# A change to a kernel

A Trainium2 kernel in raw Bass. Each change is traced through the code before it is run; then its result is given, and at the end why.

## The inputs

From the reference program:

~~~python
kernel_name = 'mk_xattn_ffn_d2_seqx_r8_0dfbd4'
~~~

The reference program's inputs, by name, type and shape:

~~~text
x: float32 [4, 256, 256]
ctx_2048: float32 [4, 256, 256]
L0_ffn_router_w: float32 [32, 256]
L0_ffn_router_b: float32 [32]
L0_ffn_gate_w: float32 [32, 192, 256]
L0_ffn_up_w: float32 [32, 192, 256]
L0_ffn_down_w: float32 [32, 256, 192]
L0_ffn_shared_gate_w: float32 [192, 256]
L0_ffn_shared_up_w: float32 [192, 256]
L0_ffn_shared_down_w: float32 [256, 192]
L1_xattn_gamma: float32 []
L1_ffn_gate_w: float32 [8, 256]
L1_ffn_w1: float32 [8, 176, 256]
L1_ffn_w2: float32 [8, 176, 256]
L1_ffn_w3: float32 [8, 256, 176]
L1_ffn_sw1: float32 [352, 256]
L1_ffn_sw2: float32 [352, 256]
L1_ffn_sw3: float32 [256, 352]
~~~

## The kernel

This version passes the check below. Parts that the changes do not touch are left out, as marked.

~~~python
from contextlib import ExitStack
import numpy as np
import concourse.bass as bass
from concourse import mybir
ALU = mybir.AluOpType
ACT = mybir.ActivationFunctionType
AX = mybir.AxisListType
F32 = mybir.dt.float32
F16 = mybir.dt.float16
BF16 = mybir.dt.bfloat16
I32 = mybir.dt.int32
U32 = mybir.dt.uint32
P = 128
BLOCK = 64
# ... lines 15 to 21 left out
HEAD = 32
class Moe:
    def __init__(self, name, E, K, half, shared, n_tok):
        self.name, self.E, self.K, self.J, self.S = name, E, K, half, shared
        most = (n_tok * K + BLOCK * E - 1) // BLOCK
        self.tiles = -(-most // 2)
# ... lines 28 to 30 left out
def mk_xattn_ffn(nc, x, ctx, ctxT, router_w0, router_b0, w_gu0, w_dn0, gamma, router_w1, w_gu1, w_dn1, out):
    NT, _, H = x.shape
    C = H // P
    n_tok = NT * P
    NB = ctx.shape[0]
    HPT = P // HEAD
    nheads = NT * HPT
    SCALE = float(HEAD) ** -0.5
    L0 = Moe("m0", router_w0.shape[2], 4, w_dn0.shape[0], 1, n_tok)
    L1 = Moe("m1", router_w1.shape[2], 2, w_dn1.shape[0], 2, n_tok)
    for L in (L0, L1):
        L.stride = L.gu + 2 * H
    with ExitStack() as es:
        def sb(name, shape, dt=F32):
            return es.enter_context(nc.sbuf_tensor(name, shape, dt))
        def sem(name):
            return es.enter_context(nc.semaphore(name))
        bank = [es.enter_context(nc.psum_tensor(f"bank{i}", [P, 512], F32)) for i in range(8)]
        W_COLS = (L0.S + L0.E) * L0.stride
        arena = sb("arena", [P, W_COLS])
        x_sb = sb("x_sb", [P, NT, H])
# ... lines 52 to 59 stand in the diff
        iota_e = sb("iota_e", [P, L0.E])
        thr = sb("thr", [P, n_tok // BLOCK])
        tokid = sb("tokid", [P, NT])
        gamma_sb = sb("gamma_sb", [P, 1])
        rw0 = sb("rw0", [P, C, L0.E])
        rb0 = sb("rb0", [P, L0.E])
# ... lines 66 to 88 left out
        def routed(name, shape_of, dt=F32, rows=P):
            flat = sb(name, [rows, max(int(np.prod(shape_of(L))) for L in (L0, L1))], dt)
            for L in (L0, L1):
                shape = shape_of(L)
                v = flat[:, 0:int(np.prod(shape))]
                small[L.name][name] = v.rearrange("p (t k) -> p t k", t=shape[0]) if len(shape) == 2 else v
        routed("lg", lambda L: (NT, L.E))
        routed("m16", lambda L: (NT, L.E), BF16)
        for n in ("top", "idxf"):
            routed(n, lambda L: (NT, 8))
        routed("idx", lambda L: (NT, 8), U32)
        for n, dt in (("rw", F32), ("slotf", F32), ("tf", F32), ("pf", F32), ("sloti", I32), ("ti", I32), ("pi", I32),
                      ("back", U32)):
            routed(n, lambda L: (NT, L.K), dt)
        for n in ("s1", "s2"):
            routed(n, lambda L: (NT,))
# ... lines 105 to 111 stand in the diff
        routed("te", lambda L: (L.blocks,), rows=1)
        routed("etab", lambda L: (L.blocks,), I32, rows=1)
        nm = sb("att_nm", [P, 4, 2])
        def part(at, cols):
            return arena[:, at:at + cols], at + cols
        LATE = 4
        late0 = (W_COLS // L0.stride - LATE) * L0.stride
        at = late0
        v_c, at = part(at, NB * C * H)
        c_c, at = part(at, NB * C * H)
        wq, at = part(at, NB * C * H // 2)
# ... lines 123 to 132 left out
        for L, at in ((L0, late0), (L1, L1_SCRATCH_AT)):
# ... lines 134 to 140 left out
            at = max(at, at0)
# ... lines 142 to 152 left out
        at = 0
        _, at = part(at, (L1.S + L1.E) * L1.stride)
        vT, at = part(at, NB * C * H)
        vT = vT.rearrange("p (b k n) -> p b k n", b=NB, k=C)
        k_sb, at = part(at, NT * H)
        k_sb = k_sb.rearrange("p (t n) -> p t n", t=NT)
        pr_sb, at = part(at, 4 * 2 * H)
# ... lines 160 to 166 stand in the diff
        assert at1 <= (L0.S + 3 * EARLY) * L0.stride
        back_rows = {}
        at = BACK_AT
        for L in (L0, L1):
            r, _ = part(at, NT * L.K * H)
            back_rows[L.name] = r.rearrange("p (t k h) -> p t k h", t=NT, k=L.K)
# ... lines 173 to 175 left out
        batch_in = [sem(f"batch_in{b}") for b in range(NB)]
        ctxT_in = sem("ctxT_in")
        kv_in = [sem(f"kv_in{b}") for b in range(NB)]
        q_ready = sem("q_ready")
        small_in = sem("small_in")
        w_shared, w_early, w_late, w1_in = sem("w_shared"), sem("w_early"), sem("w_late"), sem("w1_in")
        consts = sem("consts")
        dve_step = sem("dve_step")
        pool_step = sem("pool_step")
# ... lines 185 to 196 stand in the diff
            m = {n: sem(f"{L.name}_{n}") for n in (
                "xn_ready xn_stored rt_T rt_Tsb logits exp_in exp_out onehots t_done xT_copied gu_second dn_second g_done "
                "sg_ready h_ready ht_done hT_copied d_done y_copied ").split()}
            m["xg_in"] = [sem(f"{L.name}_xg_in{i}") for i in range(BUFS)]
            m["y_stored"] = [sem(f"{L.name}_y_stored{i}") for i in range(BUFS)]
            m["early"] = {n: sem(f"{L.name}_early_{n}") for n in
                          "g_done evacuated h_ready ht_done hT_copied d_done y_copied added".split()}
            m["after"] = {n: sem(f"{L.name}_after_{n}") for n in
                          "g_done evacuated h_ready ht_done hT_copied d_done added".split()}
            m.update(routed_once, nth=1 if L is L0 else 2)
            if L is L0:
                m["rows_in"] = [sem(f"{L.name}_rows_in{i}") for i in range(3)]
# ... lines 209 to 225 stand in the diff
        def inverse_deviation(engine, link, tiles, scale):
            a, b = tiles[0], tiles[-1] + 1
            h, r, w = ve[:, a:b], rstd[:, a:b], nt[:, a:b]
            link(engine.tensor_scalar(h, mv[:, a:b, 1], LN_EPS, -0.5 / scale ** 2, ALU.add, ALU.mult))
            link(engine.tensor_scalar(r.bitcast(I32), h.bitcast(I32), -0.5, float(0x5F3759DF - 2 ** 30 - 2 ** 22),
                                      ALU.mult, ALU.add))
            for _ in range(3):
                link(engine.tensor_tensor(w, h, r, ALU.mult))
                link(engine.tensor_tensor(w, w, r, ALU.mult))
                if engine is nc.vector:
                    link(engine.scalar_tensor_tensor(out=r, in0=w, scalar=1.5, in1=r, op0=ALU.add, op1=ALU.mult))
# ... lines 237 to 243 stand in the diff
                sp.dma_start(x_sb[:, t:t + 2, :], x[t:t + 2].rearrange("t p h -> p t h")).then_inc(batch_in[t // 2], 16)
            n0 = L0.S + L0.E
            def experts(L, a, b, w_gu, w_dn, done):
                w = arena[:, a * L.stride:b * L.stride].rearrange("p (e c) -> p e c", c=L.stride)
                sp.dma_start(w[:, :, 0:L.gu], w_gu[:, a:b, :]).then_inc(done, 16)
# ... lines 249 to 255 stand in the diff
                sp.wait_ge(m["t_done"], s - BUFS + 1)
                sp.dma_start(xg[:, s % BUFS, :], xn_d[L.name][t * P:(t + 1) * P, :]).then_inc(m["rows_in"][s % BUFS], 16)
            def store_tiles(L):
                m = M[L.name]
                for s in range(L.tiles):
                    sp.wait_ge(m["y_copied"], s + 1)
                    sp.dma_start(ys_d[L.name][s * P:(s + 1) * P, :], ysb[:, s % BUFS, :]).then_inc(m["y_stored"][s % BUFS], 16)
                    if L.tiles - BUFS < s + 1 <= L.tiles - BUFS + len(last_work[L.name]):
                        shared_rows(L, s + BUFS)
                    if L is L0 and kv_free <= s + 1 < kv_free + 2 * NB:
                        b, second_half = divmod(s + 1 - kv_free, 2)
                        if second_half:
                            sp.dma_start(vT[:, b], ctxT[b].rearrange("(k p) n -> p k n", p=P)).then_inc(kv_in[b], 16)
# ... lines 269 to 271 left out
                for b in range(BUFS):
                    sp.wait_ge(m["y_stored"][b], 16 * (L.tiles // BUFS))
            sp.wait_ge(ctxT_in, 16)
            experts(L0, 0, L0.S, w_gu0, w_dn0, w_shared)
            for i, a in enumerate(range(L0.S, n0 - LATE, EARLY)):
                if i == 2:
                    sp.wait_ge(xq_ready, 2)
# ... lines 279 to 281 left out
            sp.wait_ge(M["m0"]["t_done"], 1)
            experts(L0, n0 - LATE, n0 - last, w_gu0, w_dn0, w_late)
            sp.wait_ge(M["m0"]["early"]["g_done"], n_early["m0"])
            sp.wait_ge(M["m0"]["after"]["g_done"], n_mid["m0"])
            experts(L0, n0 - last, n0, w_gu0, w_dn0, w_late)
            store_tiles(L0)
            sp.wait_ge(M["m0"]["d_done"], L0.tiles + len(last_work["m0"]))
            for k in range(2):
                sp.wait_ge(*returned(L0, NT - 1, L0.K - 2 + k))
# ... lines 291 to 295 left out
            for t in range(NT):
                sp.wait_ge(out_ready, t + 1)
                sp.dma_start(out[t], x_sb[:, t, :]).then_inc(stored, 16)
            sp.wait_ge(stored, 16 * NT)
        @block.gpsimd
        def _(pool):
            step = [0]
            def link(ins):
                step[0] += 1
                ins.then_inc(pool_step, 1)
                pool.wait_ge(pool_step, step[0])
# ... lines 307 to 329 left out
            pool.wait_ge(stats_ready, 1)
            inverse_deviation(nc.gpsimd, link, range(h), 1.0)
            link(nc.gpsimd.tensor_tensor(nmr[:, 0:h], mv[:, 0:h, 0], rstd[:, 0:h], ALU.mult))
            nc.gpsimd.tensor_scalar(nmr[:, 0:h], nmr[:, 0:h], -1.0, None, ALU.mult).then_inc(ln_ready, 1)
            def early_shared(L):
                q, work = M[L.name]["early"], early_work[L.name]
                for n in range(len(work) + 1):
                    if n < len(work):
                        pool.wait_ge(q["evacuated"], n + 1)
                        if n >= 2:
                            pool.wait_ge(q["ht_done"], n - 1)
                        nc.gpsimd.tensor_tensor(hh[:, n % 2, 0:2 * L.J], sg[:, n % 2, 0:2 * L.J], up[:, n % 2, 0:2 * L.J],
                                                ALU.mult).then_inc(q["h_ready"], 1)
                    if n >= 1:
                        t = work[n - 1][1]
                        pool.wait_ge(q["y_copied"], n)
                        nc.gpsimd.tensor_tensor(x_sb[:, t, :], x_sb[:, t, :], ysb[:, (n - 1) % 2, :],
                                                ALU.add).then_inc(q["added"], 1)
            def gathers(L):
# ... lines 349 to 351 left out
                for s in range(L.tiles):
                    b = s % BUFS
                    if s >= BUFS:
                        pool.wait_ge(m["t_done"], s - BUFS + 1)
# ... lines 356 to 384 stand in the diff
            gather_back(L1)
        @block.scalar
        def _(act):
# ... lines 388 to 390 left out
            act.dma_start(rb0[:], router_b0.to_broadcast([P, L0.E])).then_inc(small_in, 16)
            act.dma_start(rw1[:], router_w1).then_inc(small_in, 16)
            act.dma_start(gamma_sb[:], gamma.to_broadcast([P, 1])).then_inc(small_in, 16)
            def normalise(t, done):
                nc.scalar.activation(xn[:, t, :], x_sb[:, t, :], ACT.Identity, bias=nmr[:, t:t + 1],
                                     scale=rstd[:, t:t + 1]).then_inc(done, 1)
# ... lines 397 to 415 left out
            def early_shared(L, start=0, end=None):
                q, J2, N = M[L.name]["early"], 2 * L.J, len(early_work[L.name])
                for n in range(start, N + 1 if end is None else end):
                    if n >= 1:
                        hT_out(L, q, n - 1)
                    if n < N:
                        act.wait_ge(q["g_done"], n + 1)
                        if n >= 2:
                            act.wait_ge(q["h_ready"], n - 1)
                        nc.scalar.activation(sg[:, n % 2, 0:J2], bank[4 + n % 2][:, 0:J2], ACT.Silu)
                        nc.scalar.activation(up[:, n % 2, 0:J2], bank[4 + n % 2][:, J2:2 * J2],
                                             ACT.Copy).then_inc(q["evacuated"], 1)
                    if L is L0 and n == 0:
                        act.wait_ge(M["m0"]["exp_in"], 1)
                        nc.scalar.activation(small["m0"]["rw"][:], small["m0"]["rw"][:],
                                             ACT.Exp).then_inc(M["m0"]["exp_out"], 1)
                    if n >= 1:
                        act.wait_ge(q["d_done"], n)
                        if n >= 3:
                            act.wait_ge(q["added"], n - 2)
                        nc.scalar.activation(ysb[:, (n - 1) % 2, :], bank[7][:, 0:H], ACT.Copy).then_inc(q["y_copied"], 1)
# ... lines 437 to 447 left out
            def tiles(L):
                m, d = M[L.name], small[L.name]
                top = (L.S + L.E - 1) * L.stride
# ... lines 451 to 484 left out
            early_shared(L0)
            after_shared(L0, 0, n_mid["m0"])
            act.wait_ge(w_early, 32 * -(-(L0.E - LATE) // EARLY))
            tiles(L0)
            def softmax_exp(g):
# ... lines 490 to 516 stand in the diff
            act.wait_ge(M["m1"]["exp_in"], 2)
            for n in ("rw", "lg"):
                nc.scalar.activation(small["m1"][n][:], small["m1"][n][:], ACT.Exp).then_inc(M["m1"]["exp_out"], 1)
            after_shared(L1, n_mid["m1"], len(after_work["m1"]))
        @block.vector
        def _(dve):
            step = [0]
            def link(ins):
                step[0] += 1
                ins.then_inc(dve_step, 1)
                dve.wait_ge(dve_step, step[0])
            V = nc.vector
            def statistics(tiles, arrived=None):
                for t in tiles:
                    if arrived is not None and t % 2 == 0:
                        dve.wait_ge(arrived[t // 2], 16)
                    ins = V.bn_stats(st[:, t, :], x_sb[:, t, :])
                link(ins)
                for t in tiles:
                    ins = V.bn_aggr(mv[:, t, :], st[:, t, :])
                return ins
            def normalise(tiles, done=None):
                for t in tiles:
                    ins = V.tensor_scalar(xn[:, t, :], x_sb[:, t, :], mv[:, t, 0:1], rstd[:, t:t + 1],
                                          ALU.subtract, ALU.mult)
                    if done is not None:
                        ins.then_inc(done, 1)
                return ins
            def layernorm(tiles, done=None):
                link(statistics(tiles))
                inverse_deviation(V, link, tiles, 1.0)
                return normalise(tiles, done)
# ... lines 549 to 554 left out
            V.tensor_reduce(amc[:], ctx16, AX.X, ALU.max, apply_absolute_value=True).then_inc(amc_ready, 1)
# ... lines 556 to 559 left out
            V.tensor_scalar(diag[0:16, :], ident[0:16, 0:16], col16[0:16, :], None, ALU.mult).then_inc(diag_ready, 1)
            def negated_means(a, b, done):
                V.scalar_tensor_tensor(out=nmr[:, a:b], in0=mv[:, a:b, 0], scalar=-1.0, in1=rstd[:, a:b],
                                       op0=ALU.mult, op1=ALU.mult).then_inc(done, 1)
# ... lines 564 to 590 left out
            for t in range(NT):
# ... lines 592 to 600 left out
                if t == NT // 2:
                    dve.wait_ge(x1_ready, NT // 2)
                    statistics(range(NT // 2)).then_inc(stats_ready, 1)
            dve.wait_ge(x1_ready, NT)
# ... lines 605 to 629 stand in the diff
                    V.tensor_tensor(d["lg"][:], d["lg"][:], d["top"][:, :, 0:1].broadcast_to([P, NT, E]),
                                    ALU.subtract).then_inc(m["exp_in"], 1)
                dve.wait_ge(m["counts"], m["nth"])
# ... lines 633 to 639 stand in the diff
                                ALU.is_ge).then_inc(m["cmp"], 1)
                link(V.tensor_scalar(d["startb"][:], bank[3][:, 16:16 + E], float(BLOCK), None, ALU.mult))
                link(V.tensor_tensor(r["base"], bank[2][:, 0:NT * E].rearrange("p (t e) -> p t e", t=NT),
                                     d["startb"][:].unsqueeze(1).broadcast_to([P, NT, E]), ALU.add))
                link(V.tensor_tensor(r["pr"], r["oh"], r["base"].unsqueeze(2).broadcast_to([P, NT, K, E]), ALU.mult))
                link(V.tensor_reduce(d["slotf"][:], r["pr"], AX.X, ALU.add))
# ... lines 646 to 654 left out
                for t in range(NT):
                    w = r["til1"][:, t * K:(t + 1) * K, :]
                    V.tensor_scalar(w, w, tokid[:, t:t + 1], None, ALU.mult)
                    for k in range(K):
                        V.tensor_scalar(r["pos1"][:, t * K + k, :], iota16[:], d["pf"][:, t, k:k + 1], None,
                                        ALU.is_equal).then_inc(m["onehots"], 1)
                dve.wait_ge(m["owner"], m["nth"])
                link(V.tensor_scalar(d["te"][:], bank[1][0:1, 0:L.blocks], float(E - 1), None, ALU.min))
                V.tensor_scalar(d["etab"][:], d["te"][:], float(L.S), float(L.stride), ALU.add,
                                ALU.mult).then_inc(m["table_e"], 1)
                dve.wait_ge(m["tokens"], m["nth"])
                V.tensor_copy(d["tab"][:], bank[0][:, 0:L.tiles]).then_inc(m["table"], 1)
            def after_shared(L, a, b, last=False):
                q, J2, work = M[L.name]["after"], 2 * L.J, after_work[L.name]
                for n in range(a, b + 1):
                    if n < b:
# ... lines 671 to 673 left out
                        V.tensor_tensor(hh[:, n % 2, 0:J2], sg[:, n % 2, 0:J2], bank[4 + n % 2][:, J2:2 * J2],
                                        ALU.mult).then_inc(q["h_ready"], 1)
                    if n > a:
                        t = work[n - 1][1]
                        dve.wait_ge(q["d_done"], n)
                        V.tensor_tensor(x_sb[:, t, :], x_sb[:, t, :], bank[7][:, 0:H], ALU.add).then_inc(q["added"], 1)
# ... lines 680 to 682 left out
            def tiles(L, between=None):
                m, d = M[L.name], small[L.name]
                J2 = 2 * L.J
                top = (L.S + L.E - 1) * L.stride
# ... lines 687 to 699 left out
                def y_copy(s):
                    dve.wait_ge(m["d_done"], s + 1)
                    if s >= L.tiles:
                        t = last_work[L.name][s - L.tiles][1]
                        V.tensor_tensor(x_sb[:, t, :], x_sb[:, t, :], bank[6 + s % 2][:, 0:H],
                                        ALU.add).then_inc(m["y_copied"], 1)
# ... lines 706 to 712 left out
                dve.wait_ge(m["early"]["added"], n_early[L.name])
                every_tile = L.tiles + len(last_work[L.name])
                for s in range(every_tile):
# ... lines 716 to 720 left out
                    V.tensor_tensor(hh[:, s % 2, 0:J2], sg[:, s % 2, 0:J2], bank[2 + s % 2][:, J2:2 * J2],
                                    ALU.mult).then_inc(m["h_ready"], 1)
# ... lines 723 to 730 left out
            def combine(L, t, ready):
                m, d, rows = M[L.name], small[L.name], back_rows[L.name]
# ... lines 733 to 746 left out
            def routed_shares():
                d = small["m0"]
                dve.wait_ge(M["m0"]["exp_out"], 1)
# ... lines 750 to 753 left out
            end = L0.tiles + len(last_work["m0"])
            dve.wait_ge(small_in, 64)
            dve.wait_ge(M["m0"]["early"]["added"], n_early["m0"])
            dve.wait_ge(M["m0"]["after"]["added"], n_mid["m0"])
            tiles(L0, {1: routed_shares})
            def head_max(g):
                dve.wait_ge(s_done, g + 1)
                if g >= 4:
# ... lines 762 to 784 stand in the diff
            head_max(0)
            head_max(1)
# ... lines 787 to 815 stand in the diff
            tiles(L1)
            dve.wait_ge(M["m1"]["early"]["added"], n_early["m1"])
            d = small["m1"]
            dve.wait_ge(M["m1"]["exp_out"], 2)
            link(V.tensor_reduce(d["s2"][:], d["lg"][:], AX.X, ALU.add))
            link(V.reciprocal(d["s2"][:], d["s2"][:]))
# ... lines 822 to 824 left out
        def _(pe):
            T = nc.tensor
            pe.wait_ge(consts, 8)
            pe.wait_ge(amc_ready, 1)
            T.transpose(bank[2][0:16, 0:P], amc[:], ident[:]).then_inc(amcT_done, 1)
            pe.wait_ge(diag_ready, 1)
            T.matmul(bank[3][:, 0:16], ones32[0:16, :], diag[0:16, :], start=True, stop=True).then_inc(amb_done, 1)
# ... lines 832 to 846 left out
            def shared_steps(L, part, a, b, start, end):
                q = M[L.name][part]
                work = (early_work if part == "early" else after_work)[L.name]
                J2 = 2 * L.J
                for n in range(start, end):
                    if n > a:
                        pe.wait_ge(q["h_ready"], n)
                        if n >= 2:
                            pe.wait_ge(q["hT_copied"], n - 1)
                        for h in range(2):
                            ins = T.transpose(bank[6][0:L.J, h * P:(h + 1) * P], hh[:, (n - 1) % 2, h * L.J:(h + 1) * L.J],
                                              ident[:])
                        ins.then_inc(q["ht_done"], 1)
                    if n < b:
                        i, t = work[n]
                        if n >= 2:
                            pe.wait_ge(q["evacuated"], n - 1)
                            pe.wait_ge(q["h_ready"], n - 1)
                        for c in range(C):
                            at = i * L.stride + c * 2 * J2
                            ins = T.matmul(bank[4 + n % 2][:, 0:2 * J2], RS[L.name]["xT"][:, t, c, :],
                                           arena[:, at:at + 2 * J2], start=(c == 0), stop=(c == C - 1))
                        ins.then_inc(q["g_done"], 1)
                    if n > a:
                        pe.wait_ge(q["hT_copied"], n)
                        if n >= 2:
                            pe.wait_ge(q["y_copied" if part == "early" else "added"], n - 1)
                        elif part == "after":
                            pe.wait_ge(M[L.name]["early"]["y_copied"], n_early[L.name])
                        for h in range(2):
                            at = work[n - 1][0] * L.stride + L.gu + h * H
                            ins = T.matmul(bank[7][:, 0:H], hT[0:L.J, (n - 1) % 2, h, :], arena[0:L.J, at:at + H],
                                           start=(h == 0), stop=(h == 1))
# ... lines 880 to 886 stand in the diff
                    for c in range(C):
                        at = ((t % 2) * C + c) * P
                        ins = T.transpose(bank[i % 2][:, at:at + P], xn[:, t, c * P:(c + 1) * P], ident[:])
                ins.then_inc(m["rt_T"], 1)
            def routing(L, rw, w_in, turned=0):
                m, d, r = M[L.name], small[L.name], RS[L.name]
                E, K = L.E, L.K
                for i in range(turned, 2):
                    turn_rows(L, i)
                for i in range(NT // 2):
                    if L is L0 and i == 2:
                        turn_rows(L, 2)
                        turn_rows(L, 3)
                    elif L is L1 and i == 1:
# ... lines 901 to 908 stand in the diff
                        o = bank[2][:, t * E:(t + 1) * E]
                        for c in range(C):
                            ins = T.matmul(o, r["xT"][:, t, c, :], rw[:, c, :], start=(c == 0), stop=(c == C - 1))
# ... lines 912 to 919 stand in the diff
                ins.then_inc(m["counts"], 1)
                T.matmul(bank[2][:, 0:NT * E], tri16[:], d["m16"][:].rearrange("p t e -> p (t e)"), start=True, stop=False,
                         skip_group_check=True)
                for t in range(NT - 1):
                    n = NT - 1 - t
                    T.matmul(bank[2][:, (t + 1) * E:NT * E], ones16[:],
# ... lines 926 to 943 stand in the diff
                top = (L.S + L.E - 1) * L.stride
                gu2, dn2 = second[L.name]
                pe.wait_ge(m["table_e"], m["nth"])
# ... lines 947 to 960 left out
                def gate_up(s, c, off):
                    if s >= L.tiles:
                        at = off + c * 2 * J2
# ... lines 964 to 966 left out
                    T.matmul(bank[2 + s % 2][0:BLOCK, 0:2 * J2], xT[:, s % 2, c, 0:BLOCK],
                             arena[:, bass.ds(off + c * 2 * J2, 2 * J2)], start=(c == 0), stop=(c == C - 1),
                             tile_position=(0, 0))
# ... lines 970 to 979 left out
                def down(s, off):
# ... lines 981 to 985 left out
                    for a in range(2):
                        if s >= L.tiles:
                            at = off + L.gu + a * H
# ... lines 989 to 991 left out
                        T.matmul(bank[6 + s % 2][0:BLOCK, 0:H], hT[0:L.J, s % 2, a, 0:BLOCK],
                                 arena[0:L.J, bass.ds(off + L.gu + a * H, H)], start=(a == 0), stop=(a == 1),
                                 tile_position=(0, 0))
# ... lines 995 to 1000 left out
                for s in range(every_tile):
# ... lines 1002 to 1014 left out
                    after = weights_of(s + 1) if s + 1 < every_tile else None
# ... lines 1016 to 1024 left out
            def scores(p):
                t = p // 2
                pe.wait_ge(kv_in[t // 2], 32)
                pe.wait_ge(q_ready, t + 1)
                if p >= 2:
                    pe.wait_ge(p_raw, 4 * (p - 1))
                for q in range(2):
                    for g in (2 * p, 2 * p + 1):
                        rows = slice(g % HPT * HEAD, (g % HPT + 1) * HEAD)
# ... lines 1034 to 1037 left out
            def turn_p(g):
                pe.wait_ge(p_raw, 2 * g + 2)
                if g >= 2:
                    pe.wait_ge(pT_ready, g - 1)
                for k in range(2):
                    for q in range(2):
                        ins = T.transpose(bank[4 + g % 2][:, (2 * k + q) * P:(2 * k + q + 1) * P],
# ... lines 1045 to 1064 stand in the diff
            for p in range(nheads // 2):
                turn_p(2 * p)
                turn_p(2 * p + 1)
# ... lines 1068 to 1071 left out
            pe.wait_ge(p_raw, 2 * (nheads - 2))
# ... lines 1073 to 1077 left out
            shared_steps(L1, "after", n_mid["m1"], len(after_work["m1"]), n_mid["m1"], len(after_work["m1"]) + 1)
def kernel(**inputs):
# ... lines 1080 to 1100 left out
    H = x.shape[2]
# ... lines 1102 to 1114 left out
~~~

## The check

Each version is built for the chip and then run in the instruction-level simulator with its race detector on. The run must end, and the outputs must be finite and agree with the reference within bounds. A version can fail by a data race, a semaphore race, a deadlock, NaN or inf, wrong values, a read of memory that it has not written, or a refusal by the build. The simulator fills memory that was never written with NaN and refuses most reads of bytes that still belong to an earlier tile.

## Change 1, to the kernel above

~~~diff
--- before.py
+++ after.py
@@ -52,8 +52,8 @@
         xn = sb("xn", [P, NT, H])
         ident = sb("ident", [P, P])
         ident16 = sb("ident16", [P, P], BF16)
-        tri16 = sb("tri16", [P, P], BF16)
-        tri_in16 = sb("tri_in16", [P, P], BF16)
+        tri2 = sb("tri2", [P, 2, P], BF16)
+        tri16, tri_in16 = tri2[:, 0, :], tri2[:, 1, :]
         ones16 = sb("ones16", [P, P], BF16)
         ones32 = sb("ones32", [P, P])
         iota16 = sb("iota16", [P, P], F16)
@@ -105,7 +105,7 @@
         routed("junk", lambda L: (n_tok // BLOCK,))
         for n in ("cnt", "ntc", "endc"):
             routed(n, lambda L: (1,))
-        routed("ntr", lambda L: (P,), BF16)
+        routed("ntr", lambda L: (2, L.E), BF16)
         routed("cmp", lambda L: (L.blocks,), BF16)
         routed("startb", lambda L: (L.E,))
         routed("tab", lambda L: (L.tiles,), U32)
@@ -160,7 +160,9 @@
         pT_sb, at = part(at, 2 * HPT * 2 * H)
         pr_sb = pr_sb.rearrange("p (b q k) -> p b q k", b=4, q=2)
         pT_sb = pT_sb.rearrange("p (b k q) -> p b k q", b=2 * HPT, k=2)
-        inv_sb, at = part(at, H)
+        sum_sb, at = part(at, 2 * 2 * HPT)
+        inv_sb, at = part(at, 2 * 2 * HPT)
+        sum_sb, inv_sb = (s.rearrange("p (b q h) -> p b q h", b=2, q=2) for s in (sum_sb, inv_sb))
         att_sb, at = part(at, H)
         assert at <= L1_SCRATCH_AT
         c_x, at1 = part((L0.S + 2 * EARLY) * L0.stride, NT * H)
@@ -185,12 +187,10 @@
         amc_ready, amcT_done, diag_ready, amb_done = (sem(n) for n in ("amc_ready", "amcT_done", "diag_ready", "amb_done"))
         c_mag, wq_ready, xq_ready, xqT_done, xqT_sb, xp_done, x1_ready = (
             sem(n) for n in ("c_mag", "wq_ready", "xq_ready", "xqT_done", "xqT_sb", "xp_done", "x1_ready"))
-        rows_back = [sem(f"rows_back{i}") for i in range(3)]
-        under_way = {"m0": 2, "m1": 3}
+        rows_back = [sem(f"rows_back{i}") for i in range(2)]
         def returned(L, t, k):
-            j, n = t * L.K + k, under_way[L.name]
-            earlier = NT * L0.K // 2 if L is L1 and j % n < 2 else 0
-            return rows_back[j % n], 16 * (earlier + j // n + 1)
+            j = t * L.K + k + (NT * L0.K if L is L1 else 0)
+            return rows_back[j % 2], 16 * (j // 2 + 1)
         routed_once = {n: sem(f"routing_{n}") for n in "mask counts ntiles starts cmp owner tokens table_e table".split()}
         M = {}
         for L in (L0, L1):
@@ -209,17 +209,18 @@
             M[L.name] = m
         x2_ready, s_done, nm_ready, p_raw, tp_done, pT_ready, av_done, x3_ready = (
             sem(n) for n in ("x2_ready", "s_done", "nm_ready", "p_raw", "tp_done", "pT_ready", "av_done", "x3_ready"))
-        inv_ready, att_ready = sem("inv_ready"), sem("att_ready")
+        inv_ready, att_raw, att_ready = sem("inv_ready"), sem("att_raw"), sem("att_ready")
         stats_ready, rstd_ready = sem("stats_ready"), sem("rstd_ready")
         ln_ready, ln1_done = sem("ln_ready"), sem("ln1_done")
+        chain_ready, last_ready = sem("chain_ready"), sem("last_ready")
         out_ready, stored = sem("out_ready"), sem("stored")
         block = es.enter_context(nc.Block())
         late_tile = (L0.E - LATE) // 2
         kv_free = -(-(L0.full + -(-((L1.S + L1.E) * L1.stride + 2 * NT * H) // L0.stride) - L0.S) // 2)
         assert kv_free + 2 * NB <= L0.tiles
         every = {L.name: [(i, t) for i in range(L.S) for t in range(NT)] for L in (L0, L1)}
-        n_early = {"m0": 4, "m1": 4}
-        n_mid = {"m0": 1, "m1": 3}
+        n_early = {"m0": 4, "m1": 1}
+        n_mid = {"m0": 1, "m1": 1}
         early_work = {n: every[n][:n_early[n]] for n in every}
         last_work = {"m0": every["m0"][n_early["m0"] + n_mid["m0"]:], "m1": []}
         after_work = {n: every[n][n_early[n]:len(every[n]) - len(last_work[n])] for n in every}
@@ -237,7 +238,8 @@
                 else:
                     link(engine.tensor_scalar(w, w, 1.5, None, ALU.add))
                     link(engine.tensor_tensor(r, w, r, ALU.mult))
-        by_pool = {5: ((4, 5), SCALE), 12: ((0, 1), 1.0), 14: ((6, 7), SCALE), 20: ((2, 3), 1.0), 28: ((4, 5), 1.0)}
+        by_pair = {4: (2, 3), 12: (4, 5), 19: (6, 7)}
+        by_pool = {22: (0, 1), 24: (2, 3), 28: (4, 5)}
         @block.sync
         def _(sp):
             for t in range(0, NT, 2):
@@ -249,7 +251,11 @@
                 sp.dma_start(w[0:L.J, :, L.gu:L.stride], w_dn[:, a:b, :]).then_inc(done, 16)
             def store_xn(L):
                 m = M[L.name]
-                sp.wait_ge(m["xn_ready"], NT)
+                if L is L1:
+                    sp.wait_ge(m["xn_ready"], NT - 2)
+                    sp.wait_ge(last_ready, 2)
+                else:
+                    sp.wait_ge(m["xn_ready"], NT)
                 sp.dma_start(xn_d[L.name].rearrange("(t p) h -> p t h", p=P), xn[:]).then_inc(m["xn_stored"], 16)
             def shared_rows(L, s):
                 m, t = M[L.name], last_work[L.name][s - L.tiles][1]
@@ -356,29 +362,27 @@
                     nc.gpsimd.indirect_dma_start(
                         out=xg[:, b, :], out_offset=None, in_=xn_d[L.name],
                         in_offset=bass.IndirectOffsetOnAxis(ap=d["tab"][:, s:s + 1], axis=0)).then_inc(m["xg_in"][b], 16)
-            def gather_back(L, after=None):
+            def gather_back(L):
                 m, d = M[L.name], small[L.name]
                 for b in range(BUFS):
                     pool.wait_ge(m["y_stored"][b], 16 * (L.tiles // BUFS))
                 for t in range(NT):
                     for k in range(L.K):
                         landed, count = returned(L, t, k)
-                        if t * L.K + k >= under_way[L.name]:
+                        if t * L.K + k >= 2:
                             pool.wait_ge(landed, count - 16)
                         nc.gpsimd.indirect_dma_start(
                             out=back_rows[L.name][:, t, k, :], out_offset=None, in_=ys_d[L.name],
                             in_offset=bass.IndirectOffsetOnAxis(ap=d["back"][:, t, k:k + 1], axis=0)
                         ).then_inc(landed, 16)
-                    if after is not None and t == after[0]:
-                        after[1]()
             def deviations(i):
                 pool.wait_ge(stats_ready, i + 2)
-                inverse_deviation(nc.gpsimd, link, *by_pool[sorted(by_pool)[i]])
+                inverse_deviation(nc.gpsimd, link, by_pool[sorted(by_pool)[i]], 1.0)
                 pool.sem_inc(rstd_ready, 1)
             early_shared(L0)
             gathers(L0)
-            gather_back(L0, (5, lambda: deviations(0)))
-            for i in range(1, len(by_pool)):
+            gather_back(L0)
+            for i in range(len(by_pool)):
                 deviations(i)
             early_shared(L1)
             gathers(L1)
@@ -490,27 +494,40 @@
                 act.wait_ge(nm_ready, g + 1)
                 if g >= 4:
                     act.wait_ge(tp_done, g - 3)
+                t, h = divmod(g, HPT)
+                if t >= 2:
+                    act.wait_ge(inv_ready, t - 1)
                 for q in range(2):
                     nc.scalar.activation(pr_sb[:, g % 4, q, :], bank[g % 4][:, q * H:(q + 1) * H], ACT.Exp,
-                                         bias=nm[:, g % 4, q:q + 1]).then_inc(p_raw, 1)
+                                         bias=nm[:, g % 4, q:q + 1],
+                                         accum_out=sum_sb[:, t % 2, q, h:h + 1]).then_inc(p_raw, 1)
             def pT_copy(g):
                 act.wait_ge(tp_done, g + 1)
                 if g >= 2 * HPT:
                     act.wait_ge(av_done, g // HPT - 1)
                 nc.scalar.activation(pT_sb[:, g % (2 * HPT)].rearrange("p k q -> p (k q)"), bank[4 + g % 2][:],
                                      ACT.Copy).then_inc(pT_ready, 1)
-            for g in range(3):
-                softmax_exp(g)
+            def queries(n, tiles):
+                act.wait_ge(chain_ready, n)
+                for t in tiles:
+                    normalise(t, q_ready)
+            queries(1, [0])
+            softmax_exp(0)
+            softmax_exp(1)
+            queries(2, [1])
+            softmax_exp(2)
             for g in range(nheads):
                 pT_copy(g)
                 if g == nheads - 1:
                     router_copies(L1, [0])
                 if g + 3 < nheads:
                     softmax_exp(g + 3)
+                if g - 1 in by_pair:
+                    queries(3 + sorted(by_pair).index(g - 1), by_pair[g - 1])
             router_copies(L1, (1, 2))
-            early_shared(L1, 0, 2)
+            early_shared(L1, 0, 1)
             router_copies(L1, [3])
-            early_shared(L1, 2)
+            early_shared(L1, 1)
             after_shared(L1, 0, n_mid["m1"])
             act.wait_ge(w1_in, 96)
             tiles(L1)
@@ -605,25 +622,30 @@
             def routing(L):
                 m, d, r = M[L.name], small[L.name], RS[L.name]
                 E, K = L.E, L.K
-                dve.wait_ge(m["logits"], NT)
                 lg = bank[2][:, 0:NT * E].rearrange("p (t e) -> p t e", t=NT)
                 if L is L0:
                     dve.wait_ge(small_in, 64)
-                    link(V.tensor_tensor(d["lg"][:], lg, rb0[:].unsqueeze(1).broadcast_to([P, NT, E]), ALU.add))
-                else:
-                    link(V.tensor_copy(d["lg"][:], lg))
-                for t in range(NT):
-                    ins = V.max(d["top"][:, t, :], d["lg"][:, t, :])
-                link(ins)
-                for t in range(NT):
-                    ins = V.max_index(d["idx"][:, t, :], d["top"][:, t, :], d["lg"][:, t, :])
-                link(ins)
-                link(V.tensor_copy(d["idxf"][:], d["idx"][:]))
-                link(V.tensor_tensor(r["oh"], iota_e[:, 0:E].unsqueeze(1).unsqueeze(1).broadcast_to([P, NT, K, E]),
-                                     d["idxf"][:, :, 0:K].unsqueeze(3).broadcast_to([P, NT, K, E]), ALU.is_equal))
-                with nc.allow_low_precision(reason="sums of at most one 1"):
-                    V.tensor_reduce(d["m16"][:], r["oh"].rearrange("p t k e -> p t e k"), AX.X,
-                                    ALU.add).then_inc(m["mask"], 1)
+                cut = NT // 2 if L is L0 else NT - 2
+                for a, b in ((0, cut), (cut, NT)):
+                    n = b - a
+                    dve.wait_ge(m["logits"], b)
+                    if L is L0:
+                        link(V.tensor_tensor(d["lg"][:, a:b, :], lg[:, a:b, :],
+                                             rb0[:].unsqueeze(1).broadcast_to([P, n, E]), ALU.add))
+                    else:
+                        link(V.tensor_copy(d["lg"][:, a:b, :], lg[:, a:b, :]))
+                    for t in range(a, b):
+                        ins = V.max(d["top"][:, t, :], d["lg"][:, t, :])
+                    link(ins)
+                    for t in range(a, b):
+                        ins = V.max_index(d["idx"][:, t, :], d["top"][:, t, :], d["lg"][:, t, :])
+                    link(ins)
+                    link(V.tensor_copy(d["idxf"][:, a:b, :], d["idx"][:, a:b, :]))
+                    link(V.tensor_tensor(r["oh"][:, a:b], iota_e[:, 0:E].unsqueeze(1).unsqueeze(1).broadcast_to([P, n, K, E]),
+                                         d["idxf"][:, a:b, 0:K].unsqueeze(3).broadcast_to([P, n, K, E]), ALU.is_equal))
+                    with nc.allow_low_precision(reason="sums of at most one 1"):
+                        ins = V.tensor_reduce(d["m16"][:, a:b, :], r["oh"][:, a:b].rearrange("p t k e -> p t e k"), AX.X, ALU.add)
+                ins.then_inc(m["mask"], 1)
                 V.tensor_tensor(d["rw"][:], d["top"][:, :, 0:K], d["top"][:, :, 0:1].broadcast_to([P, NT, K]),
                                 ALU.subtract).then_inc(m["exp_in"], 1)
                 if L is L1:
@@ -633,7 +655,7 @@
                 link(V.tensor_copy(d["cnt"][0:E, :], bank[3][0:E, 0:1]))
                 link(V.tensor_scalar(d["junk"][0:E, :], thr[0:E, :], d["cnt"][0:E, :], None, ALU.is_lt, ALU.add,
                                      accum_out=d["ntc"][0:E, :]))
-                V.tensor_scalar(d["ntr"][0:E, :], ones16[0:E, :], d["ntc"][0:E, :], None, ALU.mult).then_inc(m["ntiles"], 1)
+                V.tensor_scalar(d["ntr"][0:E, :, :], tri2[0:E, :, 0:E], d["ntc"][0:E, :], None, ALU.mult).then_inc(m["ntiles"], 1)
                 dve.wait_ge(m["starts"], m["nth"])
                 link(V.tensor_copy(d["endc"][0:E, :], bank[3][0:E, 8:9]))
                 V.tensor_scalar(d["cmp"][0:E, :], iota16[0:E, 0:L.blocks], d["endc"][0:E, :], None,
@@ -762,23 +784,26 @@
                     dve.wait_ge(p_raw, 2 * g - 6)
                 V.tensor_reduce(nm[:, g % 4, :], bank[g % 4][:].rearrange("p (q k) -> p q k", q=2),
                                 AX.X, ALU.max, negate=True).then_inc(nm_ready, 1)
+            def head_inverses(t):
+                dve.wait_ge(p_raw, 2 * HPT * (t + 1))
+                if t >= 2:
+                    dve.wait_ge(av_done, t - 1)
+                V.reciprocal(inv_sb[:, t % 2], sum_sb[:, t % 2]).then_inc(inv_ready, 1)
             def tile_out(t):
                 dve.wait_ge(av_done, t + 1)
-                V.reciprocal(inv_sb, bank[6 + t % 2][:, H:2 * H]).then_inc(inv_ready, 1)
-                dve.wait_ge(inv_ready, t + 1)
-                V.scalar_tensor_tensor(out=att_sb, in0=bank[6 + t % 2][:, 0:H], scalar=gamma_sb[:], in1=inv_sb,
-                                       op0=ALU.mult, op1=ALU.mult).then_inc(att_ready, 1)
+                V.tensor_scalar(att_sb, bank[6 + t % 2][:, 0:H], gamma_sb[:], None, ALU.mult).then_inc(att_raw, 1)
+                dve.wait_ge(att_raw, t + 1)
+                V.tensor_tensor(att_sb, att_sb, bank[6 + t % 2][:, H:2 * H], ALU.mult).then_inc(att_ready, 1)
                 dve.wait_ge(att_ready, t + 1)
                 V.tensor_tensor(x_sb[:, t, :], x_sb[:, t, :], att_sb, ALU.add).then_inc(x3_ready, 1)
             def take(t):
                 combine(L0, t, x2_ready)
                 dve.wait_ge(x2_ready, t + 1)
             dve.wait_ge(M["m0"]["y_copied"], end)
-            def queries(tiles, deviations=False):
-                if not deviations:
-                    link(statistics(tiles))
-                    inverse_deviation(V, link, tiles, SCALE)
-                normalise(tiles, q_ready)
+            def queries(tiles):
+                link(statistics(tiles))
+                inverse_deviation(V, link, tiles, SCALE)
+                negated_means(tiles[0], tiles[-1] + 1, chain_ready)
             take(0)
             queries([0])
             take(1)
@@ -787,29 +812,29 @@
             queries([1])
             head_max(2)
             head_max(3)
-            between = {0: lambda: take(2), 1: lambda: take(3), 2: lambda: queries([2, 3]), 4: lambda: take(4),
-                       5: lambda: take(5), 12: lambda: take(6), 14: lambda: take(7)}
+            takes = {3: 2, 4: 3, 9: 4, 12: 5, 16: 6, 19: 7}
             for g in range(nheads):
-                if g in between:
-                    between[g]()
+                if g in takes:
+                    take(takes[g])
+                if g in by_pair:
+                    queries(by_pair[g])
                 if g in by_pool:
-                    statistics(by_pool[g][0]).then_inc(stats_ready, 1)
+                    statistics(by_pool[g]).then_inc(stats_ready, 1)
                 if g - 3 in by_pool:
-                    group_tiles, scale = by_pool[g - 3]
                     dve.wait_ge(rstd_ready, sum(k <= g - 3 for k in by_pool))
-                    if scale == SCALE:
-                        queries(group_tiles, True)
-                    else:
-                        normalise(group_tiles, M["m1"]["xn_ready"])
+                    normalise(by_pool[g - 3], M["m1"]["xn_ready"])
                 if g + 4 < nheads:
                     head_max(g + 4)
+                if g % HPT == HPT - 1:
+                    head_inverses(g // HPT)
                 if g % HPT == 2 and g > HPT:
                     t = g // HPT - 1
                     tile_out(t)
                     dve.wait_ge(x3_ready, t + 1)
+            layernorm([NT - 2], last_ready)
             tile_out(NT - 1)
             dve.wait_ge(x3_ready, NT)
-            layernorm([NT - 2, NT - 1], M["m1"]["xn_ready"])
+            layernorm([NT - 1], last_ready)
             routing(L1)
             after_shared(L1, 0, n_mid["m1"])
             dve.wait_ge(w1_in, 96)
@@ -880,7 +905,10 @@
                         ins.then_inc(q["d_done"], 1)
             def turn_rows(L, i):
                 m = M[L.name]
-                pe.wait_ge(m["xn_ready"], 2 * i + 2)
+                if L is L1 and i == NT // 2 - 1:
+                    pe.wait_ge(last_ready, 2)
+                else:
+                    pe.wait_ge(m["xn_ready"], 2 * i + 2)
                 if i >= 2:
                     pe.wait_ge(m["rt_Tsb"], i - 1)
                 for t in (2 * i, 2 * i + 1):
@@ -901,8 +929,7 @@
                         turn_rows(L, 2)
                     elif L is L1 and i == 3:
                         pe.wait_ge(*w_in)
-                        pe.wait_ge(att_ready, NT)
-                        shared_steps(L, "early", 0, n_early[L.name], 0, 2)
+                        shared_steps(L, "early", 0, n_early[L.name], 0, 1)
                         turn_rows(L, 3)
                     pe.wait_ge(m["rt_Tsb"], i + 1)
                     for t in (2 * i, 2 * i + 1):
@@ -912,8 +939,10 @@
                         ins.then_inc(m["logits"], 1)
                 N = n_early[L.name]
                 pe.wait_ge(*w_in)
-                first = 1 if L is L0 else 3
-                shared_steps(L, "early", 0, N, first - 1, first)
+                if L is L0:
+                    shared_steps(L, "early", 0, N, 0, 1)
+                else:
+                    pe.wait_ge(att_ready, NT)
                 pe.wait_ge(m["mask"], m["nth"])
                 for t in range(NT):
                     ins = T.matmul(bank[3][0:E, 0:1], d["m16"][:, t, :], ones16[:, 0:1], start=(t == 0), stop=(t == NT - 1))
@@ -926,18 +955,20 @@
                              d["m16"][:, t:t + 1, :].broadcast_to([P, n, E]), start=False, stop=(t == NT - 2),
                              skip_group_check=True)
                 pe.wait_ge(m["ntiles"], m["nth"])
-                T.matmul(bank[3][:, 16:16 + E], d["ntr"][0:E, :], tri16[0:E, 0:E], start=True, stop=True)
-                T.matmul(bank[3][0:E, 8:9], tri_in16[0:E, 0:E], d["ntr"][0:E, 0:1], start=True, stop=True).then_inc(m["starts"], 1)
+                T.matmul(bank[3][0:E, 8:9], d["ntr"][0:E, 1, :], ones16[0:E, 0:1], start=True, stop=True)
+                T.matmul(bank[3][:, 16:16 + E], ones16[0:E, :], d["ntr"][0:E, 0, :], start=True, stop=True).then_inc(m["starts"], 1)
                 pe.wait_ge(m["cmp"], m["nth"])
                 T.matmul(bank[1][0:1, 0:L.blocks], ones16[0:E, 0:1], d["cmp"][0:E, :], start=True,
                          stop=True).then_inc(m["owner"], 1)
-                shared_steps(L, "early", 0, N, first, N + 1)
+                shared_steps(L, "early", 0, N, 1, N + 1)
+                begun = 0 if L is L0 else 1
+                shared_steps(L, "after", 0, n_mid[L.name], 0, begun)
                 for a in range(NT * K):
                     pe.wait_ge(m["onehots"], a + 1)
                     ins = T.matmul(bank[0][:, 0:L.tiles], r["pos1"][:, a, :], r["til1"][:, a, :], start=(a == 0),
                                    stop=(a == NT * K - 1))
                 ins.then_inc(m["tokens"], 1)
-                shared_steps(L, "after", 0, n_mid[L.name], 0, n_mid[L.name] + 1)
+                shared_steps(L, "after", 0, n_mid[L.name], begun, n_mid[L.name] + 1)
             def tiles(L):
                 m, d = M[L.name], small[L.name]
                 J2 = 2 * L.J
@@ -1045,20 +1076,21 @@
                                           pr_sb[:, g % 4, q, k * P:(k + 1) * P], ident[:])
                 ins.then_inc(tp_done, 1)
             def values(t):
-                pe.wait_ge(pT_ready, HPT * (t + 1))
+                pe.wait_ge(inv_ready, t + 1)
                 if t >= 2:
                     pe.wait_ge(att_ready, t - 1)
+                for q in range(2):
+                    for h in range(HPT):
+                        T.matmul(bank[6 + t % 2][h * HEAD:(h + 1) * HEAD, H + q * P:H + (q + 1) * P],
+                                 inv_sb[:, t % 2, q, h:h + 1].broadcast_to([P, HEAD]), ident[:], start=True, stop=True,
+                                 tile_position=(0, h * HEAD))
+                pe.wait_ge(pT_ready, HPT * (t + 1))
                 for k in range(2):
                     for h in range(HPT):
                         rows = slice(h * HEAD, (h + 1) * HEAD)
                         at = (t % 2) * P + h * HEAD
-                        T.matmul(bank[6 + t % 2][rows, 0:H], vT[:, t // 2, k, at:at + HEAD], pT_sb[:, (HPT * t + h) % (2 * HPT), k, :],
+                        ins = T.matmul(bank[6 + t % 2][rows, 0:H], vT[:, t // 2, k, at:at + HEAD], pT_sb[:, (HPT * t + h) % (2 * HPT), k, :],
                                  start=(k == 0), stop=(k == 1), tile_position=(0, h * HEAD))
-                for k in range(2):
-                    for h in range(HPT):
-                        rows = slice(h * HEAD, (h + 1) * HEAD)
-                        ins = T.matmul(bank[6 + t % 2][rows, H:2 * H], ones32[:, 0:HEAD], pT_sb[:, (HPT * t + h) % (2 * HPT), k, :],
-                                       start=(k == 0), stop=(k == 1), tile_position=(0, h * HEAD))
                 ins.then_inc(av_done, 1)
             scores(0)
             scores(1)
~~~

### Trace

1. Hunks in order.
 - `tri2` [P,2,P] BF16 replaces two tensors; `tri16` and `tri_in16` become views of it.
 - `ntr` becomes (2, E) BF16.
 - The arena scratch gains `sum_sb`; `inv_sb` shrinks to (b=2, q=2, h).
 - `rows_back`: two semaphores serve both layers.
 - New semaphores `att_raw`, `chain_ready`, `last_ready`; `n_early` m1 4→1, `n_mid` m1 3→1.
 - `by_pair` = {4:(2,3), 12:(4,5), 19:(6,7)}; `by_pool` = {22, 24, 28}.
 - `store_xn` L1: waits on `xn_ready` 6 and `last_ready` 2.
 - Pool: `gather_back` loses its callback; deviations all come later.
 - ACT: `accum_out` into `sum_sb`; the query normalisation moves here, signalling `q_ready`.
 - DVE routing runs in two tile groups; `ntr` is made from `tri2`.
 - DVE: `head_inverses`, new `tile_out`, `queries` ends in `negated_means(..., chain_ready)`, new schedule, two last layernorms.
 - PE: `turn_rows` wait, shared-step split, `starts` matmuls, and `values` with inverses broadcast into columns H:2H of bank 6/7.

2. `starts` matmuls. `ntr[e,j,n] = tri2[e,j,n]*ntc[e]`. `ones16[0:E,:]` as lhsT with `ntr[:,0,:]` gives the sum over e of ntc[e]·tri[e,n] on every partition, into bank 3 columns 16:16+E, as before. `ntr[:,1,:]` as lhsT with a ones column gives the same `endc` sum. The second instruction carries the increment, and the skill page "TensorE: Matmul & The Clock Gate" says matmuls complete in program order, so `starts` covers both. The code filling the tri tables is left out; both names still point at their own half.

3. `rows_back`. For L0, j runs 0..31 and each semaphore reaches 16·16=256. For L1, j starts at 32: semaphore 0, count 16·17=272. Within a layer, the wait at `>= 2` is `count - 16`, so one transfer per semaphore is in flight. The counts agree.

4. Last tiles of L1. `by_pool` normalises six tiles with `xn_ready`, giving 6 = NT-2. `layernorm([6], last_ready)` and `layernorm([7], last_ready)` give 2. `turn_rows` for i=3 waits 2; i=2 waits `xn_ready` 6. Tile outputs precede statistics: tile 1 at g=10 before 22, tile 3 at g=18 before 24, tile 5 at g=26 before 28, tile 6 at g=30 before its layernorm. This closes.

5. `values`. Does the broadcast give the inverse on the right axis? out[m,n] = Σ_k inv[k]·ident[k,n] = inv[n] on 32 partitions of head h, for 128 columns at H+q·P; with H=256 the highest column is 512, one bank. The `start=True` writes clear bits in that bank and quadrant; the next matmul on 0:H has `start=(k == 0)` and its own group stays alone. `tile_out` multiplies one PSUM input with SBUF `att_sb`, within the one-PSUM-input rule, with `att_raw` waited between.

6. Inverses. `head_inverses(0)` at g=3 waits `p_raw` 8; `head_max(7)` in the same trip already waits 2·7-6=8. Reuse of `sum_sb` for t=2 waits `inv_ready` 1, posted at DVE trip 3 before ACT needs it. No cycle at this place.

7. Query chain count. DVE `queries` is called for [0], [1], then at g=4, 12, 19: `chain_ready` 1..5. ACT waits 1, 2, then 3+index = 3, 4, 5. Numbers agree. The order on each engine remains to be walked.

8. Walk of the first pair, tiles (2,3). DVE trip g=3: `take(2)`, `head_max(7)`, inverses. Trip g=4: `take(3)`, `queries((2, 3))` posts `chain_ready`=3, then `head_max(8)`, which does `dve.wait_ge(s_done, g + 1)` with value 9.
 ACT trips: g=4 does `pT_copy(4)`, `softmax_exp(7)`; `g - 1` = 3 is not a key. Trip g=5 does `pT_copy(5)`, then `softmax_exp(8)`, then `if g - 1 in by_pair` (4 is a key) `queries(3, (2, 3))`.

9. What does head 8 need? Its scores come from PE `scores(4)`, as `for g in (2 * p, 2 * p + 1)` covers 8 and 9, and `t = p // 2` = 2. It waits `pe.wait_ge(q_ready, t + 1)`, value 3. Who raises `q_ready` to 3? In the new code the DVE `queries` no longer calls `normalise(tiles, q_ready)`; the only increments are ACT's `normalise(t, q_ready)`: tile 0 →1, tile 1 →2, tiles 2 and 3 at ACT trip 5 →3, 4.

10. Closing the loop: ACT trip 5 stands in `softmax_exp(8)` at `act.wait_ge(nm_ready, g + 1)`, value 9. `nm_ready` 9 is posted by `head_max(8)`, which stands at `s_done` 9. That requires `scores(4)`, standing at `q_ready` 3. That requires ACT's `queries(3, ...)`, which is behind `softmax_exp(8)` in ACT's own program order. Three waits and ACT's own program order form a cycle.

11. Could `s_done` reach 9 without `scores(4)`? The incrementing lines 1034 to 1037 are left out. `head_max(g)` reads bank g%4 guarded only by `s_done >= g+1`; for that wait to mean head g's scores in the passing version, counts 1..8 must be heads 0..7 and the ninth head 8. In the old schedule `queries([2, 3])` ran on DVE at g=2, before `head_max(6)`, so tile 2 was ready in time. The numbers fit one increment per head.

12. The other pairs. Key 12: ACT trip 13 does `softmax_exp(16)` before `queries(4, (4, 5))`; head 16 belongs to tile 4 and needs `q_ready` 5, the same cycle. Key 19: trip 20 does `softmax_exp(23)`, and head 23 belongs to tile 5, so that one would be in time. The cycle does not depend on timing.

13. Remaining places. L1 early: PE runs step 0, then step 1; ACT runs `(0, 1)` then `(1)` to N+1=2; counts match N=1. The routing split waits logits 4 then 8 (L0), 6 then 8 (L1); `mask` is incremented once after both groups.

14. Weighing. Steps 2 to 6 and 13 show no fault in the printed lines. The cycle of steps 8 to 10 is certain on every schedule and is met at head 8, well before the output. The forecast is that ACT, DVE and PE wait on each other for ever at `softmax_exp(8)`, `head_max(8)` and `scores(4)`.

Verdict before the run: it deadlocks (chance of passing: 4 in 100).

### Result

The version failed with a data race.

~~~text
PsumBankConflict: PSUM bank conflict (core 0): PE WRITE(bank2) and the earlier DVE READ(bank2) both use PSUM bank 2, partitions 0-31, and nothing orders them: the earlier instruction is DVE instruction #121 and engine PE is only synchronized with DVE instructions through #120.
Prior Instruction I-2972 : DVE TensorTensor wait:S[m0_logits]>=4 out=[dt.float32@lg_set:[[256, 128], [1, 128]]] in=[dt.float32@bank2_set:[[512, 128], [1, 128]], dt.float32@rb0_set:[[32, 128], [0, 4], [1, 32]]] op=AluOpType.add  update:S[dve_step]++1
Current Instruction I-5681 :  PE Matmult wait:S[m0_rt_Tsb]>=3 out=[dt.float32@bank2_set+128:[[512, 128], [1, 32]]] in=[dt.float32@rw0_set:[[64, 128], [1, 32]], dt.float32@arena_set+40960:[[42240, 128], [1, 128]]] start_tensor_calc=True stop_tensor_calc=False tile_size=(128, 128) tile_position=(0, 0) 
~~~

## Trying a fix

PE's write is the logits matmul of tile 4, at bank 2 columns 128:160; it waits `m0_rt_Tsb` >= 3. DVE #121 is the first group's `tensor_tensor` after `m0_logits` >= 4, reading columns 0:128. The split from one wait for `NT` to `(0, cut), (cut, NT)` opened this race: different columns, one bank. L1 repeats it at tile 6. PE needs a signal after the first read; the first `V.max` follows that read's `link` wait, so it can carry it in both layers and keep the split. A separate cycle, found by steps 8 to 10 and 12, would show next: ACT's `queries` for pairs 4 and 12 stand behind `softmax_exp(8)` and `softmax_exp(16)`, so they move ahead.

~~~diff
--- before.py
+++ after.py
@@ -192,5 +192,6 @@
             j = t * L.K + k + (NT * L0.K if L is L1 else 0)
             return rows_back[j % 2], 16 * (j // 2 + 1)
-        routed_once = {n: sem(f"routing_{n}") for n in "mask counts ntiles starts cmp owner tokens table_e table".split()}
+        routed_once = {n: sem(f"routing_{n}") for n in
+                       "lg_read mask counts ntiles starts cmp owner tokens table_e table".split()}
         M = {}
         for L in (L0, L1):
@@ -521,8 +522,8 @@
                 if g == nheads - 1:
                     router_copies(L1, [0])
+                if g - 1 in by_pair:
+                    queries(3 + sorted(by_pair).index(g - 1), by_pair[g - 1])
                 if g + 3 < nheads:
                     softmax_exp(g + 3)
-                if g - 1 in by_pair:
-                    queries(3 + sorted(by_pair).index(g - 1), by_pair[g - 1])
             router_copies(L1, (1, 2))
             early_shared(L1, 0, 1)
@@ -637,4 +638,6 @@
                     for t in range(a, b):
                         ins = V.max(d["top"][:, t, :], d["lg"][:, t, :])
+                        if t == 0:
+                            ins.then_inc(m["lg_read"], 1)
                     link(ins)
                     for t in range(a, b):
@@ -933,4 +936,6 @@
                         turn_rows(L, 3)
                     pe.wait_ge(m["rt_Tsb"], i + 1)
+                    if i == (NT // 4 if L is L0 else NT // 2 - 1):
+                        pe.wait_ge(m["lg_read"], m["nth"])
                     for t in (2 * i, 2 * i + 1):
                         o = bank[2][:, t * E:(t + 1) * E]
~~~

PE writes tile 4 or 6 only after `lg_read` reaches 1 or 2. By then it has posted `logits` 4 or 6 and turned the last rows, so the wait should close no cycle. `chain_ready` 3 and 4 precede `head_max(8)` and `head_max(16)`, so ACT can release `q_ready` in time. One more semaphore is needed. The main risk is a further fault in the large attention change, or a dependency in the left-out lines. Chance of passing: 72 in 100.

The patched version passed the check.

The pass confirms that the version with both cures ends without a race. It did not test the ACT reorder alone, so the run does not prove the cycle, and the patched version was not run on a chip. The `lg_read` wait cures the race and keeps the split. It gives up overlap of PE's later logits with DVE's first read and one `V.max`.

## Why change 1 failed

The rule is bank × quadrant, as the Trainium skill's page "PSUM — Partial Sum Buffer" states: disjoint columns of a bank do not separate two engines. Before the change, `dve.wait_ge(m["logits"], NT)` put every logits write ahead of the read, and PE's next write to that bank waits for `mask`. A chip would be harmed if the accesses overlap: the page gives `PSUM_COLLISION`, status 1004, and mostly wrong data for colliding reads.

The trace in hindsight. Step 13 went wrong. It reduced the routing split to "waits logits 4 then 8 (L0), 6 then 8 (L1)" and checked counts and `mask` only. It took a satisfied wait for the first tiles as enough to make their read safe, without asking what PE does next in bank 2. The printed `ins.then_inc(m["logits"], 1)` sits inside PE's tile loop, and the printed waits between the two groups' writes concern rows, their copies and, in L1, also `w_in`; none is on DVE's read.

Step 14 repeated that step 13 shows no fault and forecast only the attention cycle, although L0's routing precedes attention. The cycle of steps 8 to 10 still follows if `s_done` rises once per head, as step 11 infers; the lines that raise it are left out. Step 12 finds it again at key 12. The failing version stopped at the race, before it could reach that cycle. The patched version does not have it: its ACT loop issues `queries` in trips 5 and 13 before the `softmax_exp` of the same trip.

To carry over. When a change lets one engine access part of a PSUM bank while another is still to access the rest of it in the same 32-partition quadrant, look for a wait that orders the two accesses; disjoint columns do not separate them.
